# A change to a kernel

A Trainium2 kernel in raw Bass. Each change is traced through the code before it is run; then its result is given, and at the end why.

## The inputs

From the reference program:

~~~python
kernel_name = 'mk_gnn_ffn_d2_gnn_r32_2df3e9'
~~~

The reference program's inputs, by name, type and shape:

~~~text
x: float32 [3125, 256]
src: int32 [53125]
dst: int32 [53125]
edge_weight1: float32 [53125, 1]
L0_gnn_Wq: float32 [256, 256]
L0_gnn_Wk: float32 [256, 256]
L0_gnn_Wv: float32 [256, 256]
L0_gnn_Wp: float32 [256, 256]
L0_gnn_bp: float32 [256]
L0_gnn_ln1_g: float32 [256]
L0_gnn_ln1_b: float32 [256]
L0_gnn_ln2_g: float32 [256]
L0_gnn_ln2_b: float32 [256]
L0_gnn_W1: float32 [256, 1024]
L0_gnn_b1: float32 [1024]
L0_gnn_W2: float32 [1024, 256]
L0_gnn_b2: float32 [256]
L0_ffn_router_w: float32 [8, 256]
L0_ffn_w1: float32 [8, 256, 256]
L0_ffn_b1: float32 [8, 256]
L0_ffn_w2: float32 [8, 256, 256]
L0_ffn_b2: float32 [8, 256]
L1_gnn_W0: float32 [256, 256]
L1_gnn_b0: float32 [256]
L1_gnn_g0: float32 [256]
L1_gnn_beta0: float32 [256]
L1_gnn_W1: float32 [256, 256]
L1_gnn_b1: float32 [256]
L1_gnn_g1: float32 [256]
L1_gnn_beta1: float32 [256]
L1_ffn_Wr: float32 [256, 8]
L1_ffn_br: float32 [8]
L1_ffn_ln_g: float32 [8, 256]
L1_ffn_ln_b: float32 [8, 256]
L1_ffn_W1: float32 [8, 256, 1024]
L1_ffn_b1: float32 [8, 1024]
L1_ffn_W2: float32 [8, 1024, 256]
L1_ffn_b2: float32 [8, 256]
~~~

## The kernel

This version passes the check below. Parts that the changes do not touch are left out, as marked.

~~~python
import math
import numpy as np
import concourse.bass as bass
from concourse import mybir
from contextlib import ExitStack
F32 = mybir.dt.float32
F16 = mybir.dt.float16
F32R = mybir.dt.float32r
I32 = mybir.dt.int32
U16 = mybir.dt.uint16
ALU = mybir.AluOpType
ACT = mybir.ActivationFunctionType
AX = mybir.AxisListType
ALL_MAX = bass.bass_isa.ReduceOp.max
P = 128
N = 3125
D = 256
KD = D // P
NT = -(-N // P)
E = 53125
# ... lines 21 to 28 left out
NEXP, TOPK = 8, 2
BT = 256
NBLK = (N * TOPK + NEXP * (BT - 1)) // BT
NSLOT = NBLK * BT
# ... lines 33 to 39 stand in the diff
GK = -(-(NT * -(-ET // GT) + 2 * GTURN) // P)
NG = GK * P
VW = D + HEADS
VWC = VW + 1
# ... lines 44 to 53 left out
EXACT = 4096
HEAVY = E // EXACT
HROWS = HEAVY * NQ
# ... lines 57 to 62 left out
UNUSED_ROW = SPARE_ROW + 2 * (HEAVY + NQ)
# ... lines 64 to 110 left out
class Chain:
    def __init__(self, eng, sem):
        self.eng, self.sem, self.n = eng, sem, 0
    def __call__(self, ins):
        ins.then_inc(self.sem, 1)
        self.n += 1
        self.eng.wait_ge(self.sem, self.n)
# ... lines 118 to 147 left out
def recycle_semaphores(nc):
    nums = sorted(set(nc.released_uncleared_semaphores))
    runs = []
    for n in nums:
        if runs and runs[-1][1] == n:
            runs[-1][1] = n + 1
        else:
            runs.append([n, n + 1])
# ... lines 156 to 171 left out
def finish_ln(k, tag):
    nc, ST = k["nc"], k["ST"]
    with ExitStack() as s:
        tmp = s.enter_context(nc.sbuf_tensor("ln_tmp" + tag, [P, 5, NT + 1], F32))
        msum, diff, m2, sq, std = (tmp[:, j, :] for j in range(5))
        var = k["VAR"][:]
        step = s.enter_context(nc.semaphore("ln_step" + tag))
        var_ready = s.enter_context(nc.semaphore("ln_var_ready" + tag))
        std_ready = s.enter_context(nc.semaphore("ln_std_ready" + tag))
        block = s.enter_context(nc.Block())
        @block.vector
        def _(dve):
            link = Chain(dve, step)
            dve.tensor_tensor(msum, ST[:, :, 1], ST[:, :, 4], ALU.add).then_inc(step, 1)
            dve.tensor_tensor(diff, ST[:, :, 1], ST[:, :, 4], ALU.subtract).then_inc(step, 1)
            link.n = 2
            link(dve.tensor_tensor(m2, ST[:, :, 2], ST[:, :, 5], ALU.add))
            link(dve.tensor_tensor(sq, diff, diff, ALU.mult))
            link(dve.tensor_scalar(m2, m2, 1.0 / D, None, ALU.mult))
            dve.scalar_tensor_tensor(out=var, in0=sq, scalar=0.25, in1=m2, op0=ALU.mult,
                                     op1=ALU.add).then_inc(var_ready, 1)
            dve.wait_ge(std_ready, 1)
            link(dve.reciprocal(k["RSTD"][:], std))
            link(dve.scalar_tensor_tensor(out=k["NMR"][:], in0=msum, scalar=-0.5, in1=k["RSTD"][:],
                                          op0=ALU.mult, op1=ALU.mult))
        @block.scalar
        def _(act):
            act.wait_ge(var_ready, 1)
            act.activation(std, var, ACT.Sqrt, bias=k["EPSC"][:, 0:1]).then_inc(std_ready, 1)
def front(k):
    nc, a, C, ST, X, QX = k["nc"], k["a"], k["C"], k["ST"], k["X"], k["QX"]
    TC = ETP // TCH
    PARTS = ((0, 6), (6, 15), (15, NT))
    HR = 4
    ident, ones = C[:, C_IDENT:C_IDENT + P], C[:, C_ONES:C_ONES + P]
    with ExitStack() as s:
        def sb(name, shape, dt=F32):
            return s.enter_context(nc.sbuf_tensor(name, shape, dt))
        def sem(name):
            return s.enter_context(nc.semaphore(name))
# ... lines 212 to 236 left out
        sq = [sb(f"qk_square{b}", [P, 2 * D]) for b in range(HR)]
# ... lines 238 to 254 left out
        var_ready, std_ready = sem("ln_var_ready0"), sem("ln_std_ready0")
# ... lines 256 to 292 left out
        def _(pool):
            pool.memset(k["EPSC"][:], EPS).then_inc(zeroed, 1)
            pool.memset(ST[:, NT, :], 0.0).then_inc(zeroed, 1)
# ... lines 296 to 313 left out
        def _(dve):
            link = Chain(dve, step)
            def spread_of(n):
                dve.bn_stats(ST[:, n, :], X[:, n, :]).then_inc(step, 1)
                link.n += 1
            def variance(c):
                lo, hi = PARTS[c][0], PARTS[c][1] + (c == len(PARTS) - 1)
                st = ST[:, lo:hi, :]
                msum, diff, m2, square = (ln[:, j, lo:hi] for j in range(4))
# ... lines 323 to 328 left out
                dve.scalar_tensor_tensor(out=k["VAR"][:, lo:hi], in0=square, scalar=0.25, in1=m2, op0=ALU.mult,
                                         op1=ALU.add).then_inc(var_ready, 1)
            def factors(c):
                lo, hi = PARTS[c][0], PARTS[c][1] + (c == len(PARTS) - 1)
                dve.wait_ge(std_ready, c + 1)
                link(dve.reciprocal(k["RSTD"][:, lo:hi], ln[:, 4, lo:hi]))
                link(dve.scalar_tensor_tensor(out=k["NMR"][:, lo:hi], in0=ln[:, 0, lo:hi], scalar=-0.5,
                                              in1=k["RSTD"][:, lo:hi], op0=ALU.mult, op1=ALU.mult))
            def begin(n):
                wait_if(dve, turned, n + 1 - HR)
                dve.tensor_scalar(hs[n % HR][:], X[:, n, :], k["RSTD"][:, n:n + 1], k["NMR"][:, n:n + 1], ALU.mult,
                                  ALU.add).then_inc(h_ready, 1)
# ... lines 341 to 509 left out
        def _(act):
            def deviation(c):
                lo, hi = PARTS[c][0], PARTS[c][1] + (c == len(PARTS) - 1)
                act.wait_ge(var_ready, c + 1)
                act.activation(ln[:, 4, lo:hi], k["VAR"][:, lo:hi], ACT.Sqrt,
                               bias=k["EPSC"][:, 0:1]).then_inc(std_ready, 1)
# ... lines 516 to 586 left out
def adjacency(k):
# ... lines 588 to 590 left out
    with ExitStack() as s:
        def sb(name, shape, dt=F32):
            return s.enter_context(nc.sbuf_tensor("adj_" + name, shape, dt))
        def sem(name):
            return s.enter_context(nc.semaphore("adj_" + name))
# ... lines 596 to 698 left out
        def _(act):
# ... lines 700 to 702 left out
            def last_onehot(w, b):
                p = b % 2
                f, m, v0 = chunks_of(act, ENG.Activation, w)
                with act.Fori(0, m) as j:
# ... lines 707 to 709 left out
                    act.activation(far[p][:], countf[:], ACT.Square, scale=-1.0,
                                   bias=column(smod, t)).then_inc(far_ready[p], 1)
# ... lines 712 to 719 left out
            act.activation(bound[:, 0:2], mostall[:, 0:2], ACT.Sqrt).then_inc(root_ready, 1)
# ... lines 721 to 730 left out
    return eng.tensor_scalar(out, rows, column(k["RSTD"], n), column(k["NMR"], n), ALU.mult, ALU.add)
# ... lines 732 to 738 left out
def attention_edges(k):
# ... lines 740 to 742 left out
    RING = GTURN
    SOON = RING - 1
    with ExitStack() as s:
        def sb(name, shape, dt=F32):
            return s.enter_context(nc.sbuf_tensor(name, shape, dt))
        def sem(name):
            return s.enter_context(nc.semaphore(name))
# ... lines 750 to 830 left out
        def _(act):
            def onehots(u, r, q):
                t, w = group_of(nc, ENG.Activation, k["GROUPS"], u)
                wait_if(act, oh_ready, u - 1)
                for j in range(GT):
                    ins = act.activation(dist[q][:, j, :], where[:, at(w), :].squeeze(1), ACT.Square, scale=-1.0,
                                         bias=column(k["DST"], t + j))
# ... lines 838 to 846 left out
            def step(u, r, i, first):
# ... lines 848 to 852 left out
                for j in range(GT):
                    ins = act.activation(wv[r % 4][:, j, D:VW], red[q][:, j, :], ACT.Exp, scale=1.0 / math.sqrt(HD),
                                         bias=column(k["BIAS"], t + j))
# ... lines 856 to 902 left out
def attention_max(k):
# ... lines 904 to 906 left out
    with ExitStack() as s:
        def sb(name, shape, dt=F32):
            return s.enter_context(nc.sbuf_tensor("amax_" + name, shape, dt))
        def sem(name):
            return s.enter_context(nc.semaphore("amax_" + name))
# ... lines 912 to 991 left out
def attention_out(k):
    nc, a, C, X, ACC, R, ST = k["nc"], k["a"], k["C"], k["X"], k["ACC"], k["R"], k["ST"]
    ident = C[:, C_IDENT:C_IDENT + P]
    with ExitStack() as s:
        def sb(name, shape, dt=F32):
            return s.enter_context(nc.sbuf_tensor(name, shape, dt))
        def sem(name):
            return s.enter_context(nc.semaphore(name))
# ... lines 1000 to 1029 left out
                dve.scalar_tensor_tensor(out=part[b][:].unsqueeze(1), in0=X[:, at(n), :], scalar=column(k["RSTD"], n),
                                         in1=pO[b][:, 0:D].unsqueeze(1), op0=ALU.mult,
                                         op1=ALU.add).then_inc(part_ready, 1)
# ... lines 1033 to 1035 left out
                dve.scalar_tensor_tensor(out=R[:, at(n), :], in0=part[b][:].unsqueeze(1), scalar=column(k["NMR"], n),
                                         in1=bp[:].unsqueeze(1), op0=ALU.add, op1=ALU.add).then_inc(r_ready, 1)
# ... lines 1038 to 1074 left out
def ffn_blocks(k, ln2):
    nc, a, C, X, R, ST = k["nc"], k["a"], k["C"], k["X"], k["R"], k["ST"]
# ... lines 1077 to 1087 left out
    with ExitStack() as s:
        def sb(what, shape, dt=F32):
            return s.enter_context(nc.sbuf_tensor("ffn" + what, shape, dt))
        def sem(what):
            return s.enter_context(nc.semaphore("ffn" + what))
# ... lines 1093 to 1107 left out
        small_step, spread, var_ready, std_ready = sem("_small_step"), sem("_spread"), sem("_var"), sem("_std")
# ... lines 1109 to 1123 left out
        def _(dve):
# ... lines 1125 to 1140 left out
            def step(j, b, i, first, last):
# ... lines 1142 to 1152 left out
                for r in range(BR):
                    dve.bn_stats(ST[:, at(BR * j + r), :], R[:, at(BR * j + r), :]).then_inc(spread, 1)
            def early_variance():
                msum, diff, m2, sq = (small[:, c, :] for c in range(4))
                st = ST[:, 0:EARLY, :]
                dve.wait_ge(spread, EARLY)
# ... lines 1159 to 1163 left out
                dve.scalar_tensor_tensor(out=k["VAR"][:, 0:EARLY], in0=sq, scalar=0.25, in1=m2, op0=ALU.mult,
                                         op1=ALU.add).then_inc(var_ready, 1)
            def early_factors():
                rstd = k["RSTD"][:, 0:EARLY]
                dve.wait_ge(std_ready, 1)
                link(dve.reciprocal(rstd, small[:, 4, :]))
                link(dve.scalar_tensor_tensor(out=k["NMR"][:, 0:EARLY], in0=small[:, 0, :], scalar=-0.5, in1=rstd,
                                              op0=ALU.mult, op1=ALU.mult))
# ... lines 1172 to 1208 left out
        def _(act):
            def step(j, b, i, first, last):
                if not first:
                    act.wait_ge(y_done, j - 1)
                for h in range(HC):
                    act.wait_ge(hidden_done, HC * j + h + 1)
                    act.activation(hid[b][:, h, :], pH[h % NH][:, 0:BT], ACT.Gelu,
                                   bias=pack[:, B1 + h:B1 + h + 1]).then_inc(gelu_done, 1)
# ... lines 1217 to 1223 left out
            act.wait_ge(var_ready, 1)
            act.activation(small[:, 4, :], k["VAR"][:, 0:EARLY], ACT.Sqrt, bias=k["EPSC"][:, 0:1]).then_inc(std_ready, 1)
# ... lines 1226 to 1261 left out
class Logits:
    def __init__(self, k, stack, layer, chunks_, tiles):
        nc = k["nc"]
        self.k, self.layer, self.chunks, self.tiles = k, layer, chunks_, tiles
        tag = f"logits{layer}_"
        def sem(name):
            return stack.enter_context(nc.semaphore(tag + name))
        self.router = stack.enter_context(nc.sbuf_tensor(tag + "w", [P, KD, NEXP], F32))
        self.tT = [stack.enter_context(nc.sbuf_tensor(f"{tag}turned{b}", [P, KD, P], F32)) for b in range(2)]
# ... lines 1271 to 1276 left out
    def tensor(self, pe, x_ready):
        X, C = self.k["X"], self.k["C"]
# ... lines 1279 to 1313 left out
class Heavy:
    def __init__(self, k, stack):
        nc = k["nc"]
        self.k = k
        def sb(name, shape, dt=F32):
            return stack.enter_context(nc.sbuf_tensor("heavy_" + name, shape, dt))
        self.flag, self.rank, self.number = sb("flag", [P, NT]), sb("rank", [P, NT]), sb("number", [P, NT])
        self.nought, self.pick = sb("zero", [P, NT]), sb("pick", [P, HEAVY, NT])
        self.mine, self.row, self.none = sb("mine", [P, HEAVY]), sb("row", [1, HEAVY]), sb("none", [1, HEAVY])
        self.pB = stack.enter_context(nc.psum_tensor("heavy_p_before", [P, 4 * P], F32))
        self.pS = stack.enter_context(nc.psum_tensor("heavy_p_sums", [P, 4 * P], F32))
        self.step, self.flagged, self.counted, self.picked, self.summed = (
            stack.enter_context(nc.semaphore("heavy_" + what)) for what in
            ("step", "flagged", "counted", "picked", "summed"))
    def vector(self, dve):
        k, C = self.k, self.k["C"]
        link = Chain(dve, self.step)
        wide = [P, HEAVY, NT]
# ... lines 1332 to 1338 left out
        link(dve.tensor_tensor(self.rank[:], self.rank[:], self.pS[:, 0:NT], ALU.subtract))
        link(dve.tensor_tensor(self.rank[:], self.rank[:], self.pB[:, 0:NT], ALU.add))
        link(dve.tensor_tensor(self.pick[:], self.rank[:].unsqueeze(1).to_broadcast(wide),
                               C[:, C_COUNT:C_COUNT + HEAVY].unsqueeze(2).to_broadcast(wide), ALU.is_equal))
# ... lines 1343 to 1345 left out
        link(dve.tensor_scalar(self.none[:], self.pS[0:1, NT:NT + HEAVY], 0.0, None, ALU.is_equal))
        link(dve.tensor_scalar(self.row[:], C[0:1, C_COUNT:C_COUNT + HEAVY], float(UNUSED_ROW + 1), None, ALU.add))
        link(dve.tensor_tensor(self.none[:], self.none[:], self.row[:], ALU.mult))
        link(dve.tensor_tensor(self.none[:], self.none[:], self.pS[0:1, NT:NT + HEAVY], ALU.add))
        link(dve.tensor_scalar(k["HEAVY_ROWS"][:], self.none[:], -1.0, None, ALU.add))
    def tensor(self, pe):
        C = self.k["C"]
# ... lines 1353 to 1357 left out
        pe.matmul(self.pS[:, NT:NT + HEAVY], ones, self.mine[:], start=True, stop=True).then_inc(self.summed, 1)
def heavy_row(nc, eng, k, h):
    return eng.value_load(k["HEAVY_ROWS"][0:1, h:h + 1], min_val=0, max_val=NT * P - 1)
# ... lines 1361 to 1365 left out
def ffn(k):
    nc, X, R, ST = k["nc"], k["X"], k["R"], k["ST"]
    finish_ln(k, "1")
    with ExitStack() as s:
        ln2 = s.enter_context(nc.sbuf_tensor("ln2_rows", [P, 2, D], F32))
        ffn_blocks(k, ln2)
        finish_ln(k, "2")
        early = 12
        heavy = Heavy(k, s)
        normed = s.enter_context(nc.semaphore("normed"))
# ... lines 1376 to 1381 stand in the diff
            logits.sync(sp)
        @block.tensor
        def _(pe):
            heavy.tensor(pe)
            logits.tensor(pe, x_ready)
        @block.scalar
        def _(act):
            for c, part in chunks_:
                for n in range(part.start, part.stop):
                    ins = act.activation(R[:, n, :], R[:, n, :], ACT.Identity, bias=k["NMR"][:, n:n + 1],
                                         scale=k["RSTD"][:, n:n + 1])
                ins.then_inc(normed, 1)
# ... lines 1394 to 1399 stand in the diff
            heavy.vector(dve)
            link = Chain(dve, step_done)
            for c, part in chunks_:
                dve.wait_ge(normed, c + 1)
                link(dve.tensor_tensor(R[:, part, :], R[:, part, :],
                                       ln2[:, 0:1, :].to_broadcast([P, part.stop - part.start, D]), ALU.mult))
                dve.tensor_tensor(X[:, part, :], X[:, part, :], R[:, part, :], ALU.add).then_inc(x_ready, 1)
# ... lines 1407 to 1413 stand in the diff
    byexp, bytok = [P, NT, NEXP], [P, NEXP, NT]
    tag = f"route{layer}_"
    with ExitStack() as s:
        def sb(name, shape, dt=F32):
            return s.enter_context(nc.sbuf_tensor(tag + name, shape, dt))
        def sem(name):
            return s.enter_context(nc.semaphore(tag + name))
# ... lines 1421 to 1423 left out
        m1, m2, rank, wsum = (sb(n, [P, NT]) for n in ("first", "second", "rank", "wsum"))
        member, cum, slot = sb("member", bytok), k["RUN"], sb("slot", byexp)
        before = sb("before", bytok)
# ... lines 1427 to 1441 left out
        def _(dve):
# ... lines 1443 to 1446 left out
            link = Chain(dve, step_done)
            link(dve.tensor_tensor(lg[:], k["RAW"][:, 0:NT, :], wide(k["RSTD"][:, 0:NT]), ALU.mult))
            link(dve.tensor_tensor(cand[:], k["RAW"][:, NT:NT + 1, :].to_broadcast(byexp), wide(k["NMR"][:, 0:NT]),
                                   ALU.mult))
            link(dve.tensor_tensor(lg[:], lg[:], cand[:], ALU.add))
            if layer == 1:
# ... lines 1453 to 1455 left out
                link(dve.tensor_tensor(k["NMR2"][:], k["RSTD"][:], k["RSTD"][:], ALU.mult))
                link(dve.tensor_tensor(k["RSTD2"][:], k["NMR2"][:], k["VAR"][:], ALU.mult))
            link(dve.tensor_reduce(top[:], lg[:], AX.X, ALU.max))
            dve.tensor_tensor(lg[:], lg[:], wide(top[:]), ALU.subtract).then_inc(diff_ready, 1)
            dve.wait_ge(exp_ready, 1)
            link(dve.tensor_reduce(wsum[:], prob[:], AX.X, ALU.add))
            link(dve.reciprocal(wsum[:], wsum[:]))
            link(dve.tensor_tensor(prob[:], prob[:], wide(wsum[:]), ALU.mult))
            ranks = C[:, C_RANK:C_RANK + NT * NEXP].rearrange("p (t e) -> p t e", e=NEXP)
            for m, hit in ((m1, hit1), (m2, hit2)):
# ... lines 1466 to 1473 left out
            link(dve.tensor_tensor(wsum[:], m1[:], m2[:], ALU.add))
            link(dve.tensor_scalar(wsum[:], wsum[:], 1e-12, None, ALU.max))
            link(dve.reciprocal(wsum[:], wsum[:]))
            link(dve.tensor_tensor(k["W12"][:, :, 0], m1[:], wsum[:], ALU.mult))
            link(dve.tensor_tensor(k["W12"][:, :, 1], m2[:], wsum[:], ALU.mult))
# ... lines 1479 to 1486 left out
            link(dve.tensor_tensor(cnt[:], ends[:, 1:NEXP + 1], ends[:, 0:NEXP], ALU.subtract))
# ... lines 1488 to 1491 left out
            link(dve.tensor_tensor(adj[:], binc[:], blk[:], ALU.subtract))
            link(dve.scalar_tensor_tensor(out=adj[:], in0=adj[:], scalar=float(BT), in1=ends[:, 0:NEXP], op0=ALU.mult,
                                          op1=ALU.subtract))
            link(dve.tensor_tensor(before[:].rearrange("p e t -> p (e t)"), cum[:].rearrange("p e t -> p (e t)"), totals,
                                   ALU.subtract))
# ... lines 1497 to 1517 left out
def second_ln(k):
    nc = k["nc"]
    with ExitStack() as s:
        std = s.enter_context(nc.sbuf_tensor("std2", [P, NT + 1], F32))
        std_ready, step = s.enter_context(nc.semaphore("std2_ready")), s.enter_context(nc.semaphore("ln2_step"))
        block = s.enter_context(nc.Block())
        @block.scalar
        def _(act):
            act.activation(std[:], k["RSTD2"][:], ACT.Sqrt, bias=k["EPSC"][:, 0:1]).then_inc(std_ready, 1)
        @block.vector
        def _(dve):
            link = Chain(dve, step)
            dve.wait_ge(std_ready, 1)
            link(dve.reciprocal(std[:], std[:]))
            link(dve.tensor_tensor(k["RSTD2"][:], k["RSTD"][:], std[:], ALU.mult))
            link(dve.tensor_tensor(k["NMR2"][:], k["NMR"][:], std[:], ALU.mult))
class Order:
    def __init__(self, k, stack, tag, p_keys, p_rows):
        nc = k["nc"]
        self.k, self.p_keys, self.p_rows = k, p_keys, p_rows
        def sb(name, shape, dt=F32):
            return stack.enter_context(nc.sbuf_tensor(tag + name, shape, dt))
# ... lines 1540 to 1547 left out
        self.step, self.diag_ready, self.keys_ready, self.hit_ready, self.rows_done, self.ready = (
            stack.enter_context(nc.semaphore(tag + what)) for what in
            ("step", "diag_ready", "keys_ready", "hit_ready", "rows_done", "ready"))
    def vector(self, dve):
        k, C = self.k, self.k["C"]
        link = Chain(dve, self.step)
# ... lines 1554 to 1558 left out
        link(dve.scalar_tensor_tensor(out=self.cut[:, 1, :], in0=self.cut[:, 0, :], scalar=-float(BT), in1=ends,
                                      op0=ALU.add, op1=ALU.min))
# ... lines 1561 to 1568 left out
        link(dve.scalar_tensor_tensor(out=self.tiles[:], in0=self.expert[:, 0:1].to_broadcast([P, 2]), scalar=-float(NT),
                                      in1=self.count[:], op0=ALU.mult, op1=ALU.add))
        link(dve.tensor_scalar(self.tiles[:], self.tiles[:], 0.0, float(NT - 1), ALU.max, ALU.min))
        link(dve.scalar_tensor_tensor(out=self.key[:], in0=self.tiles[:, 0:1], scalar=float(TILES), in1=self.tiles[:, 1:2],
                                      op0=ALU.mult, op1=ALU.add))
        link(dve.tensor_scalar(self.key[:], self.key[:], float(P), pid, ALU.mult, ALU.add))
        link(dve.scalar_tensor_tensor(out=self.key[:], in0=self.past[:], scalar=float(TILES * TILES * P), in1=self.key[:],
                                      op0=ALU.mult, op1=ALU.add))
        dve.tensor_scalar(self.diag[:], ident, self.key[:, 0:1], None, ALU.mult).then_inc(self.diag_ready, 1)
        link(dve.scalar_tensor_tensor(out=self.tiles[:, 1:2], in0=self.past[:], scalar=float(P), in1=self.tiles[:, 1:2],
                                      op0=ALU.mult, op1=ALU.add))
# ... lines 1580 to 1583 left out
        link(dve.scalar_tensor_tensor(out=self.word[:], in0=self.expert[:], scalar=64.0, in1=pid, op0=ALU.mult,
                                      op1=ALU.add))
# ... lines 1586 to 1616 left out
    X, own = k["X"], slice(GN * g, GN * g + GN)
# ... lines 1618 to 1630 left out
def experts(k, layer):
    nc, a, C, X, ST = k["nc"], k["a"], k["C"], k["X"], k["ST"]
# ... lines 1633 to 1640 left out
    RING = 8
    with ExitStack() as s:
        def sb(what, shape, dt=F32):
            return s.enter_context(nc.sbuf_tensor(tag + what, shape, dt))
        def sem(what):
            return s.enter_context(nc.semaphore(tag + what))
        pack = k["PACK"] = [sb(f"pack{b}", [P, SIZE]) for b in range(2)]
        pack_in = k["PACK_IN"] = [sem(f"pack_in{b}") for b in range(2)]
        normed = sb("normed", [P, NT, D]) if layer else k["R"][:, 0:NT, :]
# ... lines 1650 to 1657 left out
        sums, warm = [sb(f"sum{b}", [P, D]) for b in range(RING)], sb("warm", [P, 1])
# ... lines 1659 to 1667 left out
        slots_ready, first_done, x_ready, stored = sem("slots_ready"), sem("first_done"), sem("x_ready"), sem("stored")
        back_in = [k[f"y_in{own_or_first(n)}"] for n in range(NT)]
        scattered = [k[f"scattered{layer}_{g}"] for g in range(NGRP)]
# ... lines 1671 to 1676 stand in the diff
        rstd, nmr = (k["RSTD2"], k["NMR2"]) if layer else (k["RSTD"], k["NMR"])
        block = s.enter_context(nc.Block())
        slots_in = a["slots_in"].rearrange("(j r p) d -> j p r d", p=P, r=BR)
# ... lines 1680 to 1685 left out
        def _(sp):
# ... lines 1687 to 1721 left out
            if not layer:
                for e in range(NEXP):
                    sp.dma_start(every[:, e, :], a[name][e, :, 0:G]).then_inc(every_in, 16)
                for h in range(HEAVY):
                    row = heavy_row(nc, sp, k, h)
# ... lines 1727 to 1745 left out
            if not layer:
                sp.wait_ge(heavy_split, 2)
                for h in range(HEAVY):
                    row = heavy_row(nc, sp, k, h)
# ... lines 1750 to 1752 left out
                sp.wait_ge(heavy_out, 32 * HEAVY)
        @block.gpsimd
        def _(pool):
            for n in range(NT):
                pool.wait_ge(normed_ready, n + 1)
                for j in range(TOPK):
                    pool.indirect_dma_start(a["slots_in"], bass.IndirectOffsetOnAxis(ap=k["SLOT"][:, n, j:j + 1], axis=0),
                                            normed[:, n, :], None).then_inc(scattered[n // GN], 16)
# ... lines 1761 to 1768 left out
            for g in range(NGRP):
# ... lines 1770 to 1778 left out
                if g < POOLED0:
                    pool_sums(pool, k, g, [back[:, :, j, :] for j in range(TOPK)], back_in, 1, weighed, pooled, residual)
        @block.vector
        def _(dve):
# ... lines 1783 to 1807 left out
            def add_second(n):
                dve.wait_ge(first_done, n - GN * POOLED0 + 1)
                dve.scalar_tensor_tensor(out=X[:, n, :], in0=back[:, n, 1, :], scalar=k["W12"][:, n, 1:2],
                                         in1=sums[n % RING][:], op0=ALU.mult, op1=ALU.add).then_inc(x_ready, 1)
            def spread_of(n):
                if n < GN * POOLED0:
                    dve.wait_ge(pooled, TOPK * (n // GN + 1))
                else:
                    dve.wait_ge(x_ready, n - GN * POOLED0 + 1)
                dve.bn_stats(ST[:, n, :], X[:, n, :])
# ... lines 1818 to 1823 stand in the diff
            for n in range(2 * GN, NT):
                normalised(n)
            dve.tensor_scalar(k["CSLOT"][:], k["SLOT"][:], float(NSLOT), None, ALU.is_lt).then_inc(slots_ready, 1)
            dve.wait_ge(slots_ready, 1)
            dve.tensor_tensor(k["CSLOT"][:], k["CSLOT"][:], k["SLOT"][:], ALU.mult).then_inc(slots_ready, 1)
            if not layer:
                dve.wait_ge(normed_ready, NT)
                dve.tensor_tensor(X[:, 0:NT, :], X[:, 0:NT, :], normed[:], ALU.add).then_inc(residual, 1)
                counts = heavy_counts
                dve.wait_ge(heavy_in, 16 * HEAVY)
# ... lines 1834 to 1841 left out
            for n in range(GN * POOLED0):
                spread_of(n)
            sums_of = (add_first, add_second, spread_of)
            for n in range(GN * POOLED0, NT + len(sums_of) - 1):
# ... lines 1846 to 1851 stand in the diff
                _, e = block_of(nc, mybir.EngineType.Activation, k, j)
                act.copy(pack[b][:, 0:G], every[:, at(e), :].squeeze(1)).then_inc(copied, 1)
            def step(j, b, i, first, last):
                if layer:
# ... lines 1856 to 1860 left out
                for h in range(HC):
                    act.wait_ge(hidden_done, HC * j + h + 1)
                    act.activation(hid[b][:, h, :], pH[h % NH][:, 0:BT], ACT.Gelu,
                                   bias=pack[b][:, B1 + h:B1 + h + 1]).then_inc(gelu_done, 1)
# ... lines 1865 to 1870 left out
            act.activation(warm[:], k["EPSC"][:], ACT.Gelu)
            if not layer:
                act.wait_ge(order.ready, 1)
                act.wait_ge(every_in, 16 * NEXP)
                copy_weights(0, 0)
# ... lines 1876 to 1881 stand in the diff
                pe.wait_ge(rows_in[b], 16 * (half[0] + 1))
                wait_if(pe, tT_ready, j)
                for r in range(BR):
                    for c in range(KD):
# ... lines 1886 to 1915 left out
def moe(k, layer):
    nc = k["nc"]
    with ExitStack() as s:
        for name, shape, dt in (("W12", [P, NT, TOPK], F32), ("SLOT", [P, NT, TOPK], I32),
                                ("CSLOT", [P, NT, TOPK], I32), ("EPAIRS", [1, 1], I32), ("RUN", [P, NEXP, NT], F32),
                                ("ENDS", [P, NEXP + 1], F32), ("ADJ", [P, NEXP], F32), ("BINC", [P, NEXP], F32),
                                ("ORDER", [1, NB], I32), ("NEED", [1, NGRP], I32), ("WHEN", [1, NB], I32),
                                ("RSTD2", [P, NT + 1], F32), ("NMR2", [P, NT + 1], F32)):
            k[name] = s.enter_context(nc.sbuf_tensor(f"{name}_{layer}", shape, dt))
        moe_route(k, layer)
# ... lines 1926 to 1933 stand in the diff
    pid, index = C[:, C_WCOL:C_WCOL + 1], C[:, C_COUNT:C_COUNT + NO]
    EARLY = HS // P
    COUNT, FIRST = (EARLY, NT - EARLY), (0, EARLY)
# ... lines 1937 to 1945 left out
    RING, SUMS = 4, 8
# ... lines 1947 to 1953 left out
    with ExitStack() as s:
        def sb(name, shape, dt=F32):
            return s.enter_context(nc.sbuf_tensor("ge_" + name, shape, dt))
        def sem(name):
            return s.enter_context(nc.semaphore("ge_" + name))
# ... lines 1959 to 1970 left out
        gap, warm = sb("gap", [P, NT]), sb("warm", [P, 1])
        with ExitStack() as graph:
            def own(name, shape, dt):
                return graph.enter_context(nc.sbuf_tensor("ge_" + name, shape, dt))
# ... lines 1975 to 1989 left out
        normed = zT[:].rearrange("p c t -> p (c t)").rearrange("p (n d) -> p n d", d=D)
# ... lines 1991 to 2004 left out
        member, cum, before = ([carve(NEXP, COUNT[ph]) for ph in range(2)] for _ in range(3))
# ... lines 2006 to 2014 left out
        limit, end, begin, last, first, key, past, full, early, pos, shift, word, unit = (carve(1) for _ in range(13))
# ... lines 2016 to 2032 left out
        deg_done, r_ready, step, spread = sem("deg_done"), sem("r_ready"), sem("step"), sem("spread")
        cleared, biased, totals_ready = sem("sums_cleared"), sem("bias_added"), sem("totals_ready")
        spares_ready = sem("spares_ready")
        var_ready, std_ready, normal = sems("var", 4), sems("std", 4), sems("normal", 4)
# ... lines 2037 to 2074 left out
        def _(sp):
# ... lines 2076 to 2139 left out
            sp.wait_ge(x_ready, whole - GN * POOLED1)
            sp.dma_start(a["out"][GN * POOLED1 * P:whole * P, :].rearrange("(t p) d -> p t d", p=P),
                         X[:, GN * POOLED1:whole, :]).then_inc(stored, 16)
            sp.wait_ge(x_ready, NT - GN * POOLED1)
            sp.dma_start(a["out"][whole * P:N, :], X[0:N - whole * P, NT - 1, :]).then_inc(stored, 16)
            sp.wait_ge(stored, 16 * (POOLED1 + 2))
        @block.scalar
        def _(act):
# ... lines 2148 to 2170 left out
            def deviation(q):
                h = q % 2
                act.wait_ge(var_ready[q], 1)
                act.activation(small[h][:, 4, :], k["VAR"][:, SPAN[h][0]:SPAN[h][1]], ACT.Sqrt,
                               bias=k["EPSC"][:, 0:1]).then_inc(std_ready[q], 1)
# ... lines 2176 to 2195 left out
            def input_deviations(ph):
                lo, hi = SPAN[ph]
                act.wait_ge(x_var, ph + 1)
                act.activation(small[ph][:, 4, :], k["VAR"][:, lo:hi], ACT.Sqrt,
                               bias=k["EPSC"][:, 0:1]).then_inc(x_std, 1)
                act.wait_ge(x_square, ph + 1)
                act.activation(small[ph][:, 3, :], k["RSTD2"][:, lo:hi], ACT.Sqrt,
                               bias=k["EPSC"][:, 0:1]).then_inc(x_std2, 1)
# ... lines 2204 to 2233 left out
            act.activation(warm[:], k["EPSC"][:], ACT.Gelu)
            def step_of(j, b, i):
                if not (isinstance(j, int) and j < 2):
                    act.wait_ge(e_done, j - 1)
                for h in range(HC):
                    act.wait_ge(hidden_done, HC * j + h + 1)
                    act.activation(hid[b][:, h, :], pH[h % NH][:, 0:BT], ACT.Gelu,
                                   bias=pack[b][:, B1 + h:B1 + h + 1]).then_inc(gelu_done, 1)
# ... lines 2242 to 2256 left out
            for g in range(POOLED1):
# ... lines 2258 to 2261 left out
        def _(pool):
# ... lines 2263 to 2265 left out
            for i in range(2 * NT):
                layer, n = i // NT, i % NT
                pool.wait_ge(high_ready, i + 1)
                pool.tensor_tensor(ylo[:, n, :], y[i % RING], yhi[:, n, :].bitcast(F32), ALU.subtract).then_inc(low_ready, 1)
                pool.tensor_tensor(R[:, n, :], y[i % RING], brows[layer][:, 0, :], ALU.add).then_inc(biased, 1)
            for ph in range(2):
                pool.wait_ge(slots_ready, 2 * ph + 1)
                units = [u for u in range(UNITS) if SPAN[ph][0] <= UNIT_LO[u] < SPAN[ph][1]]
                for u in units:
                    for n in range(UNIT_LO[u], UNIT_LO[u + 1]):
                        pool.wait_ge(normed_ready, n + 1)
                        for j in range(TOPK):
                            pool.indirect_dma_start(a["slots_in"], bass.IndirectOffsetOnAxis(
                                ap=k["SLOT"][:, n, j:j + 1], axis=0), normed[:, n, :], None).then_inc(scattered[u], 16)
# ... lines 2280 to 2286 left out
            for g in range(NGRP):
# ... lines 2288 to 2295 left out
                            ap=k["CSLOT"][:, n, j:j + 1], axis=0)).then_inc(back_in[n], 16)
                if g < POOLED1:
                    pool_sums(pool, k, g, back, back_in, 2, weighed, pooled, weights_ready)
# ... lines 2299 to 2305 stand in the diff
                                  ALU.add).then_inc(z_ready, 1)
            def round_y(i):
                dve.wait_ge(y_ready, i + 1)
                dve.tensor_copy(yhi[:, i % NT, :], y[i % RING]).then_inc(high_ready, 1)
            def fill_spares(layer):
                dve.wait_ge(zT_ready, (layer + 1) * NT)
                for h in range(HEAVY):
                    ins = dve.tensor_copy(zT[:, :, SPARE_ROW + h:SPARE_ROW + h + 1], zT[:, :, at(heavy[h])])
# ... lines 2314 to 2325 left out
            def invert_degrees(h):
# ... lines 2327 to 2329 left out
                link(dve.reciprocal(deg, deg))
# ... lines 2331 to 2336 left out
            def spread_of(q, lo, hi):
                for c, j in list(enumerate(TAKE[q]))[lo:hi]:
                    n = FIRST[q % 2] + j
                    dve.wait_ge(r_ready, TAKEN[q] + c + 1)
                    dve.bn_stats(ST[:, n, :], R[:, n, :]).then_inc(spread, 1)
            def variance(h, ready):
                lo, hi = SPAN[h]
                st = ST[:, lo:hi, :]
                msum, diff, m2, sq = (small[h][:, j, :] for j in range(4))
                link(dve.tensor_tensor(msum, st[:, :, 1], st[:, :, 4], ALU.add))
                link(dve.tensor_tensor(diff, st[:, :, 1], st[:, :, 4], ALU.subtract))
                link(dve.tensor_tensor(m2, st[:, :, 2], st[:, :, 5], ALU.add))
                link(dve.tensor_tensor(sq, diff, diff, ALU.mult))
                link(dve.tensor_scalar(m2, m2, 1.0 / D, None, ALU.mult))
                dve.scalar_tensor_tensor(out=k["VAR"][:, lo:hi], in0=sq, scalar=0.25, in1=m2, op0=ALU.mult,
                                         op1=ALU.add).then_inc(ready, 1)
            def result_variance(q):
                dve.wait_ge(spread, TAKEN[q] + COUNT[q % 2] + (EARLY if q == 3 else 0))
                variance(q % 2, var_ready[q])
            def factors(h):
                rstd = k["RSTD"][:, SPAN[h][0]:SPAN[h][1]]
                link(dve.reciprocal(rstd, small[h][:, 4, :]))
                link(dve.scalar_tensor_tensor(out=k["NMR"][:, SPAN[h][0]:SPAN[h][1]], in0=small[h][:, 0, :], scalar=-0.5,
                                              in1=rstd, op0=ALU.mult, op1=ALU.mult))
            def result_factors(q):
                dve.wait_ge(std_ready[q], 1)
                factors(q % 2)
            def affine(q, p):
                lo, hi = PARTS[q % 2][p]
                for n in range(lo, hi):
                    dve.tensor_scalar(R[:, n, :], R[:, n, :], k["RSTD"][:, n:n + 1], k["NMR"][:, n:n + 1], ALU.mult,
# ... lines 2368 to 2375 left out
            def add_to_x(q, p):
# ... lines 2377 to 2380 left out
                for n in range(lo, hi):
                    dve.bn_stats(ST[:, n, :], X[:, n, :]).then_inc(spread, 1)
            def input_variance(ph):
                dve.wait_ge(spread, TAKEN[2 + ph] + COUNT[ph] * 2 + (EARLY if ph else 0))
                variance(ph, x_var)
            def input_factors(ph):
# ... lines 2387 to 2389 left out
                link(dve.tensor_tensor(k["NMR2"][:, lo:hi], k["RSTD"][:, lo:hi], k["RSTD"][:, lo:hi], ALU.mult))
                dve.tensor_tensor(k["RSTD2"][:, lo:hi], k["NMR2"][:, lo:hi], k["VAR"][:, lo:hi],
                                  ALU.mult).then_inc(x_square, 1)
            def second_factors(ph):
                lo, hi = SPAN[ph]
                std = small[ph][:, 3, :]
                dve.wait_ge(x_std2, ph + 1)
                link(dve.reciprocal(std, std))
                link(dve.tensor_tensor(k["RSTD2"][:, lo:hi], k["RSTD"][:, lo:hi], std, ALU.mult))
                link(dve.tensor_tensor(k["NMR2"][:, lo:hi], k["NMR"][:, lo:hi], std, ALU.mult))
            def choose(ph):
# ... lines 2401 to 2405 left out
                bias = rbias[:, NEXP * lo:NEXP * hi].rearrange("p (t e) -> p t e", e=NEXP)
                dve.wait_ge(raw_ready, ph + 1)
                link(dve.tensor_tensor(lg[ph], k["RAW"][:, lo:hi, :], by_tile(k["RSTD"][:, lo:hi]), ALU.mult))
                link(dve.tensor_tensor(cand[ph], k["RAW"][:, NT:NT + 1, :].to_broadcast(byexp),
                                       by_tile(k["NMR"][:, lo:hi]), ALU.mult))
                link(dve.tensor_tensor(lg[ph], lg[ph], cand[ph], ALU.add))
                dve.wait_ge(router_in, 32)
                link(dve.tensor_tensor(lg[ph], lg[ph], bias, ALU.add))
# ... lines 2414 to 2427 left out
                dve.tensor_tensor(gap[:, lo:hi], top2[ph], top1[ph], ALU.subtract).then_inc(gap_ready, 1)
            def place(ph):
# ... lines 2430 to 2440 left out
                link(dve.tensor_tensor(cnt[ph], ends[ph][:, 1:NEXP + 1], prior, ALU.subtract))
                if ph == 0:
                    link(dve.tensor_scalar(blk_i, cnt[0], float(BT - 1), None, ALU.add))
                else:
                    link(dve.scalar_tensor_tensor(out=room, in0=blk[0], scalar=float(BT), in1=cnt[0], op0=ALU.mult,
                                                  op1=ALU.subtract))
                    link(dve.tensor_tensor(spill, cnt[1], room, ALU.subtract))
# ... lines 2448 to 2485 left out
            def normalised(lo, hi):
                for n in range(lo, hi):
                    dve.tensor_scalar(normed[:, n, :], X[:, n, :], k["RSTD2"][:, n:n + 1], k["NMR2"][:, n:n + 1], ALU.mult,
# ... lines 2489 to 2499 left out
            def early_keys():
                cells = cell[:, :, 0:EARLY]
                link(dve.tensor_tensor(cells, cum[0], ends[0][:, 0:NEXP].unsqueeze(2).to_broadcast([P, NEXP, EARLY]),
                                       ALU.subtract))
# ... lines 2504 to 2523 left out
            def early_hits():
                position(1, AHEAD)
                link(dve.tensor_scalar(early, pos, float(AHEAD), full[:, 0:1], ALU.is_lt, ALU.mult))
                dve.tensor_scalar(hit[:, 0:AHEAD], index[:, 0:AHEAD], pos[:, 0:1], early[:, 0:1], ALU.is_equal,
# ... lines 2528 to 2536 left out
            def late_keys():
                cells = cell[:, :, EARLY:NT]
                shape = [P, NEXP, NT - EARLY]
                link(dve.tensor_tensor(cells, cum[1], ends[1][:, 0:NEXP].unsqueeze(2).to_broadcast(shape), ALU.subtract))
# ... lines 2541 to 2544 left out
                link(dve.tensor_tensor(sideB, start[1], blk[0], ALU.subtract))
# ... lines 2546 to 2559 left out
                link(dve.tensor_scalar(word, early, -1.0, 1.0, ALU.mult, ALU.add))
# ... lines 2561 to 2565 left out
                link(dve.scalar_tensor_tensor(out=key, in0=early, scalar=-float(TILES * TILES * P), in1=key, op0=ALU.mult,
# ... lines 2567 to 2572 left out
            def late_hits():
# ... lines 2574 to 2576 left out
                link(dve.tensor_scalar(past, early, -1.0, 1.0, ALU.mult, ALU.add))
# ... lines 2578 to 2595 left out
            def weights():
                dve.wait_ge(ratio_ready, 1)
                link(dve.tensor_scalar(k["W12"][:, :, 0], gap[:], 1.0, None, ALU.add))
                link(dve.reciprocal(k["W12"][:, :, 0], k["W12"][:, :, 0]))
# ... lines 2600 to 2620 left out
            add_up(0)
            round_y(1)
            for m in range(NT - 3):
                round_y(m + 2)
# ... lines 2625 to 2630 stand in the diff
            widen_totals(0)
            round_y(NT - 1)
            invert_degrees(0)
            dve.wait_ge(biased, NT)
# ... lines 2635 to 2740 left out
            def add_second(n):
                dve.wait_ge(first_done, n - GN * POOLED1 + 1)
# ... lines 2743 to 2745 left out
            for n in range(GN * POOLED1, NT + 1):
                if n > GN * POOLED1:
# ... lines 2748 to 2948 left out
def spread(row):
# ... lines 2950 to 2958 left out
def layout(inputs):
# ... lines 2960 to 2965 left out
    return {
# ... lines 2967 to 2975 left out
        "rbias1": spread(np.tile(i["L1_ffn_br"], NT)),
# ... lines 2977 to 2983 left out
def program(nc, a):
    with ExitStack() as life:
# ... lines 2986 to 2988 left out
        for name in SOFTWARE:
            k[name] = life.enter_context(nc.semaphore(name))
# ... lines 2991 to 3045 left out
~~~

## The check

Each version is built for the chip and then run in the instruction-level simulator with its race detector on. The run must end, and the outputs must be finite and agree with the reference within bounds. A version can fail by a data race, a semaphore race, a deadlock, NaN or inf, wrong values, a read of memory that it has not written, or a refusal by the build. The simulator fills memory that was never written with NaN and refuses most reads of bytes that still belong to an earlier tile.

## Change 1, to the kernel above

~~~diff
--- before.py
+++ after.py
@@ -33,7 +33,7 @@
 NB = NBLK + 2
 GN = 4
 NGRP = -(-NT // GN)
-POOLED0, POOLED1 = 4, 5
+POOLED0, POOLED1 = 3, 5
 TILES = 32
 TOGETHER = 4 * GN
 PAD_DST = NT * P
@@ -1376,6 +1376,8 @@
         step_done, x_ready = s.enter_context(nc.semaphore("ffn_step")), s.enter_context(nc.semaphore("ffn_x_ready"))
         chunks_ = [(c, slice(lo, hi)) for c, (lo, hi) in enumerate(((early, 17), (17, 21), (21, NT)))]
         logits = Logits(k, s, 0, chunks_, list(range(NT)))
+        moments = s.enter_context(nc.sbuf_tensor("ffn_ln_moments", [P, 5, NT + 1], F32))
+        var_ready, std_ready = s.enter_context(nc.semaphore("ffn_ln_var")), s.enter_context(nc.semaphore("ffn_ln_std"))
         block = s.enter_context(nc.Block())
         @block.sync
         def _(sp):
@@ -1394,6 +1396,8 @@
                 logits.scalar(act, slice(4 * c, 4 * c + 4))
             for _, part in chunks_:
                 logits.scalar(act, part)
+            act.wait_ge(var_ready, 1)
+            act.activation(moments[:, 4, :], k["VAR"][:], ACT.Sqrt, bias=k["EPSC"][:, 0:1]).then_inc(std_ready, 1)
             logits.finish(act)
         @block.vector
         def _(dve):
@@ -1407,7 +1411,19 @@
                 dve.wait_ge(x_ready, c + 1)
                 for n in range(part.start, part.stop):
                     dve.bn_stats(ST[:, n, :], X[:, n, :])
-    finish_ln(k, "3")
+            msum, diff, m2, sq, std = (moments[:, j, :] for j in range(5))
+            link(dve.tensor_tensor(msum, ST[:, :, 1], ST[:, :, 4], ALU.add))
+            link(dve.tensor_tensor(diff, ST[:, :, 1], ST[:, :, 4], ALU.subtract))
+            link(dve.tensor_tensor(m2, ST[:, :, 2], ST[:, :, 5], ALU.add))
+            link(dve.tensor_tensor(sq, diff, diff, ALU.mult))
+            link(dve.tensor_scalar(m2, m2, 1.0 / D, None, ALU.mult))
+            dve.wait_ge(normed, len(chunks_))
+            dve.scalar_tensor_tensor(out=k["VAR"][:], in0=sq, scalar=0.25, in1=m2, op0=ALU.mult,
+                                     op1=ALU.add).then_inc(var_ready, 1)
+            dve.wait_ge(std_ready, 1)
+            link(dve.reciprocal(k["RSTD"][:], std))
+            link(dve.scalar_tensor_tensor(out=k["NMR"][:], in0=msum, scalar=-0.5, in1=k["RSTD"][:], op0=ALU.mult,
+                                          op1=ALU.mult))
 def moe_route(k, layer):
     nc, a, C = k["nc"], k["a"], k["C"]
     tri, ones = (C[:, c:c + P] for c in (C_TRI, C_ONES))
@@ -1671,6 +1687,8 @@
         heavy_counts = sb("heavy_counts", [HROWS, 2, QS], U16)
         tally, residual = sem("tally"), sem("residual")
         weighed, pooled = sem("weighed"), sem("pooled")
+        moments = sb("ln_moments", [P, 5, NT + 1])
+        ln_step, var_ready, std_ready = sem("ln_step"), sem("ln_var"), sem("ln_std")
         order = Order(k, s, tag, pY[1][0], pY[1][1])
         normed_ready, landed = sem("normed_ready"), sem("landed")
         heavy_in, heavy_split, heavy_out = sem("heavy_in"), sem("heavy_split"), sem("heavy_out")
@@ -1818,6 +1836,20 @@
             def normalised(n):
                 dve.tensor_scalar(normed[:, n, :], X[:, n, :], rstd[:, n:n + 1], nmr[:, n:n + 1], ALU.mult,
                                   ALU.add).then_inc(normed_ready, 1)
+            def finish_moments():
+                link = Chain(dve, ln_step)
+                msum, diff, m2, sq, std = (moments[:, j, :] for j in range(5))
+                link(dve.tensor_tensor(msum, ST[:, :, 1], ST[:, :, 4], ALU.add))
+                link(dve.tensor_tensor(diff, ST[:, :, 1], ST[:, :, 4], ALU.subtract))
+                link(dve.tensor_tensor(m2, ST[:, :, 2], ST[:, :, 5], ALU.add))
+                link(dve.tensor_tensor(sq, diff, diff, ALU.mult))
+                link(dve.tensor_scalar(m2, m2, 1.0 / D, None, ALU.mult))
+                dve.scalar_tensor_tensor(out=k["VAR"][:], in0=sq, scalar=0.25, in1=m2, op0=ALU.mult,
+                                         op1=ALU.add).then_inc(var_ready, 1)
+                dve.wait_ge(std_ready, 1)
+                link(dve.reciprocal(k["RSTD"][:], std))
+                link(dve.scalar_tensor_tensor(out=k["NMR"][:], in0=msum, scalar=-0.5, in1=k["RSTD"][:], op0=ALU.mult,
+                                              op1=ALU.mult))
             for n in range(2 * GN):
                 normalised(n)
             order.vector(dve)
@@ -1846,6 +1878,8 @@
                 for late, part in reversed(list(enumerate(sums_of))):
                     if GN * POOLED0 <= n - late < NT:
                         part(n - late)
+            if not layer:
+                finish_moments()
         @block.scalar
         def _(act):
             def copy_weights(j, b):
@@ -1876,6 +1910,9 @@
             n = over_blocks(act, step)
             if not layer:
                 store(2 * n, 0, 2 * n + 1)
+                act.activation(warm[:], k["EPSC"][:], ACT.Sqrt)
+                act.wait_ge(var_ready, 1)
+                act.activation(moments[:, 4, :], k["VAR"][:], ACT.Sqrt, bias=k["EPSC"][:, 0:1]).then_inc(std_ready, 1)
         @block.tensor
         def _(pe):
             def turn(j, b):
@@ -1926,8 +1963,6 @@
         if layer:
             second_ln(k)
         experts(k, layer)
-        if layer == 0:
-            finish_ln(k, "4")
 def graph_and_experts(k):
     nc, a, C, X, R, ST = k["nc"], k["a"], k["C"], k["X"], k["R"], k["ST"]
     ident, ones, tri = (C[:, c:c + P] for c in (C_IDENT, C_ONES, C_TRI))
@@ -2299,7 +2334,7 @@
         @block.vector
         def _(dve):
             link = Chain(dve, step)
-            heavy = [heavy_row(nc, dve, k, h) for h in range(HEAVY)]
+            heavy = []
             def make_z(n):
                 wait_if(dve, turned, n - 1)
                 dve.tensor_scalar(z[n % 2], X[:, n, :], k["RSTD"][:, n:n + 1], k["NMR"][:, n:n + 1], ALU.mult,
@@ -2625,6 +2660,8 @@
                 if m + 4 < NT:
                     make_z(m + 4)
                 add_up(m + 1)
+                if m < HEAVY:
+                    heavy.append(heavy_row(nc, dve, k, m))
             fill_spares(0)
             add_up(NT - 2)
             add_up(NT - 1)
~~~

### Trace

1. Hunks in order.
 - `POOLED0` goes from 4 to 3. In `experts(…, 0)`, GN * POOLED0 goes from 16 to 12.
 - `ffn` gains `ffn_ln_moments` [P, 5, NT + 1] F32 and two semaphores, `ffn_ln_var` and `ffn_ln_std`.
 - The ScalarE stream of `ffn` gains a wait on `var_ready` and a Sqrt from VAR to `moments[:, 4, :]`.
 - The VectorE stream of `ffn` gains the moment arithmetic right after its `bn_stats` loop, and `finish_ln(k, "3")` goes.
 - `experts` gains `ln_moments` and semaphores `ln_step`, `ln_var`, `ln_std`.
 - `experts` gains `finish_moments()`, called at the end of the vector stream when `not layer`.
 - The ScalarE stream of `experts` gains a Sqrt warm-up, a wait and a Sqrt.
 - `moe` loses `finish_ln(k, "4")`.
 - In `graph_and_experts` the 12 `heavy_row` loads move from the head of the vector stream into the `m` loop.

2. `POOLED0 = 3`. N = 3125 gives NT = 25 and NGRP = 7. Pool sums groups 0, 1, 2, that is tiles 0 to 11. VectorE handles the rest with `for n in range(GN * POOLED0, NT + len(sums_of) - 1)`, n = 12 to 26.
 - Trip n = 12: only `add_first(12)` passes `GN * POOLED0 <= n - late`.
 - Trip n = 14: `spread_of(12)`, `add_second(13)`, `add_first(14)`. `spread_of(12)` waits `x_ready >= 1`, which `add_second(12)` raised at n = 13.
 - Trip n = 26: only `spread_of(24)`, which waits `x_ready >= 13`. Thirteen `add_second` calls (12 to 24) give exactly 13.
 - For n = 11, `dve.wait_ge(pooled, TOPK * (n // GN + 1))` wants 6, in line with three pooled groups. The body of `pool_sums` is left out. The printed counts all follow the constant.

3. New buffers. Each is 5 * 26 * 4 = 520 bytes per partition, small. The tag of `ln_moments` is layer-dependent, and `ffn_ln_moments` has its own name. The operands are fp32 SBUF on VectorE and ScalarE, which is legal. `bias=k["EPSC"][:, 0:1]` was set by Pool in `front`, long before.

4. `ffn`, who writes the bytes that the first new instruction reads? The tail of the vector stream is:
 - `dve.wait_ge(x_ready, c + 1)`
 - `for n in range(part.start, part.stop): dve.bn_stats(ST[:, n, :], X[:, n, :])`
 - then `link(dve.tensor_tensor(msum, ST[:, :, 1], ST[:, :, 4], ALU.add))`.
 The last chunk is (21, 25), so the last four instructions before it write ST tiles 21, 22, 23 and 24. The add reads columns 1 and 4 of all 26 rows of ST, tile 24 included.

5. Is there a wait between them? `Chain.__call__` issues the instruction, attaches the increment, then waits on it. Its wait therefore stands after the `msum` add, not before it. The `bn_stats` calls carry no `then_inc`, so no semaphore value can stand for their completion. The last earlier wait on the queue is on `x_ready`, raised by the add into X before the `bn_stats`. It says nothing about ST.

6. Does VectorE's own order close the gap? The Trainium skill's VectorE page says that the drain after each op does not make a same-engine read-after-write safe. With no semaphore between two consecutive ops, a read of what the previous one just wrote came back stale. One intervening op or a semaphore removed it. Here `bn_stats` of tile 24 and the add are adjacent, with neither between them. The suspicion stands.

7. What ordered this before? `finish_ln(k, "3")` opened its own `nc.Block()`, so the end of `ffn`'s block stood between the `bn_stats` and the first read of ST. The removed call took that boundary with it. Elsewhere the statistics are counted when read in the same block:
 - `front` has `.then_inc(step, 1)` with `link.n += 1`.
 - `ffn_blocks` has `.then_inc(spread, 1)` and `dve.wait_ge(spread, EARLY)`.
 - `graph_and_experts` waits on `spread` before `variance`.
 The two inlined copies have no such pair.

8. Rest of the `ffn` chain. After the `msum` add, each `link` waits for its own result. `sq` reads `diff` after its wait. The VAR write raises `var_ready`, and ScalarE waits for 1 and writes `std`. VectorE waits `std_ready >= 1` before the reciprocal. RSTD and NMR are overwritten only after `dve.wait_ge(normed, len(chunks_))`, with 3 increments from 3 chunks, so the printed ScalarE reads of RSTD and NMR are done. This part closes.

9. Could ScalarE and VectorE of `ffn` block each other? ScalarE reaches `act.wait_ge(var_ready, 1)` after its `logits.scalar` calls, which depend on PE and on `x_ready`. All printed `x_ready` increments come before the VectorE tail. No cycle appears in the printed lines. The bodies of `Logits` are left out.

10. `experts`, layer 0. `spread_of(24)` ends in `dve.bn_stats(ST[:, n, :], X[:, n, :])`, again without an increment. The next instruction is `finish_moments`' `link(dve.tensor_tensor(msum, ST[:, :, 1], …))`. The n = 26 trip issues nothing after `spread_of(24)`. The same unguarded adjacency occurs a second time. `Chain(dve, ln_step)` starts at 0 on a fresh semaphore, so its counts are otherwise sound.

11. Does the ScalarE tail of `experts` hang? Its wait on `var_ready` needs VectorE to finish its sums. `first_done` and `x_ready` have printed waits on VectorE, and the final Sqrt comes after `store(...)`. No printed increment that VectorE needs before it raises `var_ready` follows the wait. The rewrite of `warm` has no printed reader.

12. `heavy` list. HEAVY = 53125 // 4096 = 12. The loop runs `m` from 0 to 21 and appends at m = 0 to 11, so 12 entries exist before `fill_spares(0)` reads `heavy[h]`. HEAVY_ROWS was written in an earlier block. This closes.

13. Weighing. The unguarded read of ST after `bn_stats` is first met at the end of `ffn` and again at the end of `experts` layer 0. It is in the code on every schedule, since no increment exists to order it. A race detector that follows same-engine pipelines should report it. The unordered pair is met before any output is compared. The remaining doubt is whether the detector treats in-order VectorE instructions as ordered. The constant self-waits throughout the passing code, such as `dve.wait_ge(slots_ready, 1)` between two CSLOT ops, speak against that. The forecast is a data race on ST.

Verdict before the run: it fails with a data race (chance of passing: 7 in 100).

### Result

The version failed with a data race.

~~~text
RaceCondition: Single-core race (core 0)
READ(ST_kept) without proper synchronization with prior op WRITE(ST_kept) which is DVE instruction #2249, but this READ is only synchronized with DVE instructions through #2248.
Prior Instruction I-6767 : DVE BNStats wait:S[ffn_x_ready]>=3 out=[dt.float32@ST_kept_set+126:[[156, 128], [1, 6]]] in=[dt.float32@X_kept_set+5376:[[6656, 128], [1, 256]]] 
Current Instruction I-6771 : DVE TensorTensor out=[dt.float32@ffn_ln_moments_set:[[130, 128], [1, 26]]] in=[dt.float32@ST_kept_set+1:[[156, 128], [6, 26]], dt.float32@ST_kept_set+4:[[156, 128], [6, 26]]] op=AluOpType.add  update:S[ffn_step]++1
~~~

## Trying a fix

Steps 4, 5 and 10 found it. I-6767 writes `ST` from element 126 = 6 * 21, tile 21, after `ffn_x_ready` >= 3; I-6771 is the `msum` add. A repair must count each `bn_stats` and wait before that add, at both inlined copies.

~~~diff
--- before.py
+++ after.py
@@ -1411,5 +1411,5 @@
                 dve.wait_ge(x_ready, c + 1)
                 for n in range(part.start, part.stop):
-                    dve.bn_stats(ST[:, n, :], X[:, n, :])
+                    link(dve.bn_stats(ST[:, n, :], X[:, n, :]))
             msum, diff, m2, sq, std = (moments[:, j, :] for j in range(5))
             link(dve.tensor_tensor(msum, ST[:, :, 1], ST[:, :, 4], ALU.add))
@@ -1828,4 +1828,5 @@
                 dve.scalar_tensor_tensor(out=X[:, n, :], in0=back[:, n, 1, :], scalar=k["W12"][:, n, 1:2],
                                          in1=sums[n % RING][:], op0=ALU.mult, op1=ALU.add).then_inc(x_ready, 1)
+            stats_link = Chain(dve, ln_step)
             def spread_of(n):
                 if n < GN * POOLED0:
@@ -1833,10 +1834,10 @@
                 else:
                     dve.wait_ge(x_ready, n - GN * POOLED0 + 1)
-                dve.bn_stats(ST[:, n, :], X[:, n, :])
+                stats_link(dve.bn_stats(ST[:, n, :], X[:, n, :]))
             def normalised(n):
                 dve.tensor_scalar(normed[:, n, :], X[:, n, :], rstd[:, n:n + 1], nmr[:, n:n + 1], ALU.mult,
                                   ALU.add).then_inc(normed_ready, 1)
             def finish_moments():
-                link = Chain(dve, ln_step)
+                link = stats_link
                 msum, diff, m2, sq, std = (moments[:, j, :] for j in range(5))
                 link(dve.tensor_tensor(msum, ST[:, :, 1], ST[:, :, 4], ALU.add))
~~~

Every `bn_stats` in both places now completes before VectorE goes on, so the `msum` add reads finished rows. In `experts` one `Chain` carries the count of `ln_step` from the statistics into the moments, so no fixed total is needed. No buffer or semaphore is added. The remaining risk is a second fault behind the first, such as the rewrite of `warm` or an unprinted use of `POOLED0`, `RSTD` or `NMR`; a pass is likelier. Chance of passing: 83 in 100.

The patched version passed the check.

The pass confirms the cause and the forecast; the second copy was not tried alone, and the patched version was not run on a chip. The patch cures the fault but adds more order than needed: VectorE now waits after each of these `bn_stats`. "must count each `bn_stats`" is false: a counted tile 24, waited on before the add, covers the earlier ones on that queue.

## Why change 1 failed

The checker's rule, as the message prints it, is that a read needs synchronisation with the earlier write, on the same engine too. Before the change, the block boundary ahead of `finish_ln` protected these lines.

A chip is at risk too: by the Trainium skill's VectorE page, the tile 24 pair can read stale. For tile 21, with three ops between it and the add, the checker is stricter than the measured cases. This code on a chip: not run.

The trace in hindsight. The forecast was right. Steps 4 to 6 decided it: no increment on `bn_stats`, and a `link` wait that comes after the add. Step 5 is false in saying that "no semaphore value can stand for their completion", and of the `x_ready` wait that "It says nothing about ST": by the message the add is ordered through #2248, so the `bn_stats` of tiles 12 to 20, which precede the last add into X, are covered and only tiles 21 to 24 are open. Step 6 argued from tile 24 alone, while the message names tile 21, three instructions further back. Step 7 is false in saying that the removed call "took that boundary with it": the block of `ffn` still ends there, and the change moved the reads of `ST` ahead of its end. The result settles step 13's doubt: for the detector, queue order alone does not order a read after an earlier write on the same engine. Step 10's second instance was not reached by the failing run; the patched version mends it together with the first, so no run shows it alone. Steps 2, 9 and 11 leaned partly on left-out bodies.

To carry over. When work from a separate block is inlined behind its producer on VectorE, check that each write it reads, or a later compute instruction on that engine, carries an increment waited on before the first read, or that an explicit drain stands between them; a chained wait that follows the reader does not order it.
